# A change to a kernel

A Trainium2 kernel in raw Bass. Each change is traced through the code before it is run; then its result is given, and at the end why.

## The inputs

From the reference program:

~~~python
kernel_name = 'mk_cond_resid_d4_seqx_r2_8e0f27'
~~~

The reference program's inputs, by name, type and shape:

~~~text
x: float32 [4, 1024, 512]
cond_1024: float32 [4, 512]
L0_cond_Wx: float32 [512, 512]
L0_cond_Wh: float32 [512, 512]
L0_cond_b: float32 [512]
L1_cond_conv_b: float32 [512]
L1_cond_Wp: float32 [512, 128]
L1_cond_bp: float32 [128]
L1_cond_Ws: float32 [512, 64]
L1_cond_bs: float32 [64]
L1_cond_A_log: float32 [64]
L1_cond_dt_log: float32 [64]
L1_cond_Wo: float32 [64, 512]
L1_cond_bo: float32 [512]
L2_cond_Wx: float32 [512, 2048]
L2_cond_Wh: float32 [512, 2048]
L2_cond_b: float32 [2048]
L3_cond_base_layer: float32 [512, 512]
L3_cond_w1: float32 [512, 512]
L3_cond_b1: float32 [512]
L3_cond_w2: float32 [512, 8192]
L3_cond_b2: float32 [8192]
L3_cond_ln_g: float32 [512]
L3_cond_ln_b: float32 [512]
~~~

## The kernel

This version passes the check below. Parts that the changes do not touch are left out, as marked.

~~~python
import numpy as np
import concourse.bass as bass
from concourse import mybir
from contextlib import ExitStack
F32 = mybir.dt.float32
F16 = mybir.dt.float16
U32 = mybir.dt.uint32
ALU = mybir.AluOpType
ACT = mybir.ActivationFunctionType
AX = mybir.AxisListType
RMAX = bass.bass_isa.ReduceOp.max
P = 128
NB, T, D = 4, 1024, 512
CT = 32
NCH = T // CT
TOK = NB * CT
KB = D // P
QC = 32
NQ = P // QC
G = 4
GB = G * KB
NS = 64
TAPS = 4
RANK = 8
LN_EPS = 1e-5
H_SCALE = 4096.0
R_SCALE = 8192.0
NH = 2
HB = KB // NH
HG = G * HB
HW = HG * QC
RW = KB * QC
LO = 16
XS = 2 * LO
PIECES = [(a, a + 4) for a in range(0, CT, 4)]
W2C = 2048
W2G = 2 * D * RANK // W2C
W2N = W2G * KB
WQ = W2C // NQ
DP = WQ // RANK
W2BUFS = 3
VROWS = 56
XT_STEP = 4
HALO_STEP = 14
OUT_STEPS = [11, 28, 29, 30]
OUT_FREE_STEP = 8
SSM_MMS = [("u", TAPS - 1, b) for b in range(KB)] + [(c, k, b) for c in "BC" for k in range(TAPS) for b in range(KB)]
SSM_CUTS = [0, 7, 14, 22, 30, 30, 36]
EXP_STEP = 2
SERIES_STEP = 3
CT_STEP = 6
L0_STEPS = [6, 7, 8, 10]
X1_STEP = 6
WO_STEP = 9
X2_STEP = 10
HOLD_STEPS = [31]
HS = CT * NB // 2
HT = HS // 2
LOG1P = (1.9999999998028126, 0.66666679307440023, 0.39998690902876916, 0.28620722106320493, 0.21393250697162652, 0.24413067815745709)
ARRIVE_STEP = 20
L2_STEP = 12
W1_STEP = 1
GELU_STEP = 2
W2_STEPS = [5 + -(-5 * q // 4) for q in range(W2N)]
LMAX_STEP = 5
LMAX_W = 1024
LMAX_N = KB * G * D // LMAX_W
LSCALE_STEP = LMAX_STEP + LMAX_N
LSPLIT_STEP = LSCALE_STEP + 3
H0_STEPS = [LSPLIT_STEP + G * (k + 1) for k in range(KB)]
WPK_STEP = 3
CB_STEP = 9
SSM_PREP_STEP = CT - 1
LAYER_STEP = CT
FIRST_HOLD = 6
def chunk_work(i):
    return dict(rnn=0 <= i < NCH, l0=i >= 0 and i + 1 < NCH, l0_after=i >= 0 and i + 2 < NCH, mid=1 <= i <= NCH,
                lstm=2 <= i <= NCH + 1, out=3 <= i <= NCH + 2)
FIRST_FULL, LAST_FULL = 4, NCH - 3
assert (LAST_FULL + 1 - FIRST_FULL) % 2 == 0
HEAD = list(range(0, FIRST_FULL))
TAIL = list(range(LAST_FULL + 1, NCH + 3))
def resid_stack_kernel(nc, x, cond, l0_Wx, l0_Wh, l0_b, conv_b, Wp, bp, Ws, bs, A_log, dt_log, Wo, bo,
                       l2_Wx, l2_Wh, l2_b, base, w1, b1, w2, b2, ln_g, ln_b, out):
    ctx = ExitStack()
    with ctx:
        def sb(name, shape, dt=F32):
            return ctx.enter_context(nc.sbuf_tensor(name, shape, dt))
        def pb(name):
            return ctx.enter_context(nc.psum_tensor(name, [P, 512], F32))
        def sem(name):
            return ctx.enter_context(nc.semaphore(name))
        stage = sb("stage", [P, 3 * 2048])
        def reuse(at):
            return stage[:, at * KB * TOK:(at + 1) * KB * TOK]
        whl = sb("lstm_Wh_parts", [P, KB, NH, 2, NQ, HW], F16)
        whr = sb("rnn_Wh_parts", [P, KB, 2, NQ, RW], F16)
        wxl = sb("lstm_Wx", [P, KB, G * D])
# ... lines 99 to 108 left out
        b_rnn, b_lstm, b_conv, b_out, b1T, ln_gT, ln_bT = [vecT[:, a:a + w] for a, w in
            ((16, KB), (20, GB), (36, KB), (40, KB), (44, KB), (48, KB), (52, KB))]
# ... lines 111 to 116 left out
        b_lsc = sb("b_lstm_scaled", [P, NH, G, HB])
# ... lines 118 to 126 left out
        xscale = sb("lstm_in_scale", [P, 2])
        lgate = sb("lstm_gate_scale", [P, 2])
        lmax = sb("lstm_max_pieces", [P, LMAX_N])
        def hidden(v):
            return v.rearrange("p (b t n) -> p b t n", b=KB, t=CT)
        HALO = TAPS - 1
# ... lines 133 to 139 left out
        xl = [sb(f"lstm_in_{e}", [P, CT, GB, NB]) for e in range(2)]
        hl = sb("lstm_h_scaled", [P, KB, CT, NB])
        x3s = [sb("x3_scaled_0", [P, KB, CT, NB])[:, :, :, :], hidden(reuse(5))]
        orow = sb("out_rows", [P, D])
        hrs = sb("rnn_h_parts", [P, KB, LO + NB], F16)
        hls = sb("lstm_h_parts", [P, KB, LO + NB], F16)
        tr_r = [sb(f"rnn_sums_{e}", [P, KB, XS + NB]) for e in range(2)]
        tr = [[sb(f"lstm_sums_{h}{e}", [P, HG, XS + NB]) for e in range(2)] for h in range(NH)]
        gate = [sb(f"lstm_gates_2c{h}", [P, G + 1, HB * NB]) for h in range(NH)]
        cell = [t[:, G, :] for t in gate]
        prod = [sb(f"lstm_ig_fc{h}", [P, 2, HB * NB]) for h in range(NH)]
        o_s = [sb(f"lstm_o_scaled{h}", [P, HB * NB]) for h in range(NH)]
        tc = [sb(f"lstm_tanh_c{h}", [P, HB * NB]) for h in range(NH)]
        zabs, zmax, ez, den, rden, sr, qr, bt, drive, pol_a, pol_b, st_ = [
            stage[:, 3 * 512 + HS * q:3 * 512 + HS * (q + 1)] for q in range(12)]
        wpk = stage[:, 6 * 512:10 * 512].rearrange("p (k b c) -> p k b c", k=TAPS, b=KB)
        wo2 = stage[:, 10 * 512:11 * 512]
        y, ct = [stage[:, 11 * 512 + TOK * q:11 * 512 + TOK * (q + 1)].rearrange("p (h q) -> p h q", h=2) for q in range(2)]
        states = st_.rearrange("p (t n) -> p t n", n=2)
        st0 = sb("state0", [P, 2])
        spw = sb("softplus_work", [P, 9, 2])
        whl32 = wxl
# ... lines 162 to 169 left out
        crow, lnc, lnq = [t[0:NB, :, :, :].rearrange("p b t n -> p (b t n)") for t in (x2, x2s[0], x3s[0])]
        stat = sb("ln_stat", [NB, 8])
        aeT = sb("aeT", [P, KB, QC])
        hmT = sb("hmT", [P, KB, QC])
        hm_arg = sb("hm_arg", [P, KB, QC])
        psL0, psL1, psR, psOut, psX, psS, psA, psB = [pb(n) for n in
            ("ps_lstm0", "ps_lstm1", "ps_rnn", "ps_out", "ps_x", "ps_ssm", "ps_lstm_in_a", "ps_lstm_in_b")]
        psL = (psL0, psL1)
        arg_r = psR[:, RW:RW + KB * NB].rearrange("p (g n) -> p g n", n=NB)
        arg = [psL0[:, HW + h * HG * NB:HW + (h + 1) * HG * NB].rearrange("p (g n) -> p g n", n=NB) for h in range(NH)]
        psI = (psA, psB)
        cell_p = [psL1[:, HW:HW + HB * NB], psR[:, RW + KB * NB:RW + KB * NB + HB * NB]]
        d_rnnw, d_rnnx, d_x0, d_rows, d_crow, d_lstmw, d_w1, d_wx, d_ssm, d_xab, d_base, d_b2 = [sem(n) for n in
            ("d_rnnw", "d_rnnx", "d_x0", "d_rows", "d_crow", "d_lstmw", "d_w1", "d_wx", "d_ssm", "d_xab", "d_base", "d_b2")]
        d_w2 = [sem(f"d_w2_{q}") for q in range(W2BUFS)]
        q_id, q_vec, q_cleared = [sem(n) for n in ("q_id", "vec_chain", "cleared")]
        (rows_mm, x0_mm, x0_t, xr0_mm, rmax, rmax_all, r_scaled, r_hi, r_split, rnn_h0_mm, ln_var, ln_std, ln_rows, ln_mm, ln_t,
         w1_mm, hm_t, hm_ready, w2_mm, xw_ready, lmax_s, lmax_all, l_scaled, l_src, l_hi, l_split, lstm_h0_mm, ab_exp,
         ssm_consts, layer_mm, layer_ready, wpk_ready, cb_mm, cb_ready, lmax_row, lmax_top) = [sem(n) for n in (
# ... lines 189 to 206 left out
        block = ctx.enter_context(nc.Block())
        def rows(w):
            return w.rearrange("(k p) n -> p k n", p=P)
        def pipeline(eng, body):
            for i in range(NCH + 3):
                body(i, i % 2, i, chunk_work(i), chunk_work(i - 1))
        def next_chunk(eng, name):
            eng.wait_ge(go[name], 1)
            eng.sem_clear(go[name])
        @block.sync
        def _(sp):
            x_v = x.rearrange("n (i t) d -> i n t d", t=CT)
            out_v = out.rearrange("n (i t) d -> i n t d", t=CT)
            def load_w2(q):
                g, k = q // KB, q % KB
                sp.dma_start(w2s[q % W2BUFS], w2[P * k:P * (k + 1), W2C * g:W2C * (g + 1)]).then_inc(d_w2[q % W2BUFS], 16)
            sp.dma_start(xrow[:, :], x_v[0]).then_inc(d_x0, 16)
            sp.dma_start(whr32, rows(l0_Wh)).then_inc(d_rnnw, 16)
            sp.dma_start(wxr[:, :, :], rows(l0_Wx)).then_inc(d_rnnx, 16)
            sp.wait_ge(d_rows, 16 * 12)
            sp.dma_start(w1s, rows(w1)).then_inc(d_w1, 16)
            sp.dma_start(wp[:, :, :], rows(Wp)).then_inc(d_ssm, 16)
            sp.dma_start(ws[:, :, :], rows(Ws)).then_inc(d_ssm, 16)
            for h in range(2):
                sp.dma_start(wo2[NS * h:NS * (h + 1), :], Wo[:, :]).then_inc(d_ssm, 16)
            sp.dma_start(whl32[:, :, :], rows(l2_Wh)).then_inc(d_lstmw, 16)
            for q in range(W2BUFS - 1):
                load_w2(q)
            def body(i, par, known, w, p):
                S, S_last = sets[par], sets[1 - par]
                if known == 1:
                    sp.wait_ge(l_split, NH * KB * G)
                    sp.wait_ge(lstm_h0_mm, KB)
                    sp.dma_start(wxl[:, :, :], rows(l2_Wx)).then_inc(d_wx, 16)
                if w["l0_after"]:
                    sp.wait_ge(S["xT_mm"], 1)
                    sp.dma_start(xrow[:, :], x_v[i + 2]).then_inc(S["next_x_arrived"], 16)
                if known == 0:
                    sp.wait_ge(r_split, KB)
                    sp.wait_ge(rnn_h0_mm, 1)
                    for q in range(W2BUFS - 1, W2N):
                        if q >= W2BUFS:
                            sp.wait_ge(w2_mm, q - W2BUFS + 1)
                        load_w2(q)
                    sp.dma_start(baseI, rows(base)).then_inc(d_base, 16)
                    sp.wait_ge(w1_mm, 1)
                    for e, dst in ((0, xab[:, :, :]), (1, xbb)):
                        sp.wait_ge(xw_ready, W2G // 2 * (e + 1))
                        for q in range(NQ):
                            for n in range(NB):
                                sp.dma_start(dst[:, n, :].rearrange("r (a q d) -> r a q d", q=NQ, d=DP)[:, :, q, :],
                                             xw[QC * q + n:QC * q + n + 1, e, :, :, :]).then_inc(d_xab, 16)
                if p["out"]:
                    sp.wait_ge(S_last["out_stored"], 16 * NB)
                sp.wait_ge(arrive, 4)
                sp.sem_clear(set_range[1 - par])
                sp.sem_clear(arrive)
                for e in go.values():
                    sp.sem_inc(e, 1)
                if w["out"]:
                    sp.wait_ge(S["out_ready"], 1)
                    for n in range(NB):
                        sp.dma_start(out_v[i - 3, n], orow[CT * n:CT * (n + 1), :]).then_inc(S["out_stored"], 16)
# ... lines 270 to 272 left out
        def _(pool):
            nc.gpsimd.memset(ident[:, :], 0.0).then_inc(q_id, 1)
            pool.wait_ge(q_id, 1)
            nc.gpsimd.affine_select(out=ident[:, :], in_=ident[:, :], compare_op=ALU.not_equal, fill=1.0, base=0,
                                    pattern=[[-1, P]], channel_multiplier=1).then_inc(q_id, 1)
            pool.wait_ge(q_id, 2)
            nc.gpsimd.memset(ct, 0.0).then_inc(q_id, 1)
            pool.wait_ge(q_id, 3)
            pool.wait_ge(rmax, 1)
            nc.gpsimd.partition_all_reduce(wmaxa[:, 0:1], wmax[:, 0:1], P, RMAX).then_inc(rmax_all, 1)
            def body(_i, par, known, w, p):
                S, S_last = sets[par], sets[1 - par]
                n = [0]
                def step(ins):
                    n[0] += 1
                    ins.then_inc(S["pool_done"], 1)
                    pool.wait_ge(S["pool_done"], n[0])
                Q = nc.gpsimd
                def fill(s):
                    for h in range(NH):
                        if s >= 2:
                            pool.wait_ge(S[f"lstm_summed{h}"], s - 1)
                        elif p["lstm"]:
                            pool.wait_ge(S_last[f"lstm_summed{h}"], CT - 1 + s)
                        Q.tensor_copy(tr[h][s % 2][:, :, XS:XS + NB],
                                      xl[par][:, s, h * HG:(h + 1) * HG, :]).then_inc(S[f"lstm_in_ready{h}"], 1)
                def fill_rnn(s):
                    if s >= 2:
                        pool.wait_ge(S["rnn_summed"], s - 1)
                    else:
                        if p["rnn"]:
                            pool.wait_ge(S_last["rnn_summed"], CT - 1 + s)
                        if s == 0 and p["l0"]:
                            pool.wait_ge(S_last["l0_ready"], KB)
                        if s == 0 and known == 0:
                            pool.wait_ge(x0_t, 1 + KB)
                    Q.tensor_copy(tr_r[s % 2][:, :, XS:XS + NB], xr[par][:, :, s, :]).then_inc(S["rnn_x_filled"], 1)
                def x1_piece(a, z, par=par, S=S):
                    pool.wait_ge(S["rnn_tanh"], z)
                    Q.tensor_tensor(x1T[par][:, :, HALO + a:HALO + z, :], xT[par][:, :, a:z, :], hr[:, :, a:z, :], ALU.add
                                    ).then_inc(S["x1_ready"], 1)
                def x3_piece(a, z, par=par, S=S):
                    for h in range(NH):
                        pool.wait_ge(S[f"lstm_h_ready{h}"], z)
                    Q.tensor_tensor(x3s[par][:, :, a:z, :], x2s[par][:, :, a:z, :], hl[:, :, a:z, :], ALU.add
                                    ).then_inc(S["x3_ready"], 1)
                if w["lstm"]:
                    pool.wait_ge(S_last["l2_ready"], GB)
                if w["rnn"]:
                    fill_rnn(0)
# ... lines 323 to 351 left out
        def _(act):
# ... lines 353 to 372 left out
            act.dma_start(xrow[:, :], x.rearrange("n (i t) d -> i n t d", t=CT)[1]).then_inc(x_arrived, 16)
            nc.scalar.activation(stat[:, 6:7], stat[:, 2:3], ACT.Tanh).then_inc(ln_std, 1)
            act.wait_ge(r_scaled, 1)
            for k in range(KB):
                nc.scalar.activation(whr[:, k, 0, :, :].rearrange("p j (b c) -> p j b c", b=KB),
                                     whr32[:, k, :].rearrange("p (b j c) -> p j b c", b=KB, c=QC),
                                     ACT.Identity, scale=wscale[:, 0:1]).then_inc(r_hi, 1)
            act.wait_ge(r_scaled, 2)
            for m in range(KB):
                act.wait_ge(xr0_mm, m // 2 + 1)
                nc.scalar.activation(xr[0][:, m, :, :], (psA, psB)[m // 2][:, TOK * m:TOK * (m + 1)].rearrange("p (t n) -> p t n", n=NB),
                                     ACT.Identity, bias=b_rsc[:, m:m + 1], scale=xscale_r[:, :]).then_inc(x0_t, 1)
            gate_scale = act.alloc_register("gate_scale")
            rnn_scale = act.alloc_register("rnn_scale")
            act.reg_load(rnn_scale, unscale[0:1, 0:1].bitcast(U32))
            A = nc.scalar
            def body(_i, par, known, w, p):
                S, S_last = sets[par], sets[1 - par]
                def hidden_layer():
                    act.wait_ge(hm_t, 1)
                    for m in range(KB):
                        A.activation(hmT[:, m, 0:NB], hm_arg[:, m, 0:NB], ACT.Gelu, bias=b1T[:, m:m + 1]).then_inc(hm_ready, 1)
                def low_rank_rows(g):
                    act.wait_ge(w2_mm, KB * (g + 1))
                    A.activation(xw[:, g // (W2G // 2), :, g % (W2G // 2), :],
                                 (psB, psOut)[g % 2][:, 0:WQ].rearrange("p (d r) -> p r d", r=RANK), ACT.Copy).then_inc(xw_ready, 1)
                def lstm_weights(u):
                    k, g = u // G, u % G
                    src = whl32[:, k, g * D:(g + 1) * D]
                    if u == 0:
                        act.wait_ge(l_scaled, 1)
                    A.activation(src, src, ACT.Identity, scale=lgate[:, g // (G - 1):g // (G - 1) + 1]).then_inc(l_src, 1)
                    act.wait_ge(l_src, u + 1)
                    for h in range(NH):
                        A.activation(whl[:, k, h, 0, :, g * HB * QC:(g + 1) * HB * QC].rearrange("p j (b c) -> p j b c", b=HB),
                                     src.rearrange("p (h b j c) -> p h j b c", h=NH, b=HB, j=NQ)[:, h], ACT.Copy).then_inc(l_hi, 1)
                def gates(h, s):
                    act.wait_ge(S[f"lstm_summed{h}"], s + 1)
                    A.activation(gate[h][:, 0:G, :].rearrange("p g q -> p (g q)"), psL0[:, HW + h * HG * NB:HW + (h + 1) * HG * NB],
                                 ACT.Tanh, scale=gate_scale).then_inc(S[f"lstm_gated{h}"], 1)
                def out_gate(h, s):
                    act.wait_ge(S[f"lstm_gated{h}"], s + 1)
                    A.activation(o_s[h][:, :], gate[h][:, 2, :], ACT.Copy, scale=H_SCALE, bias=H_SCALE)
                def tanh_cell(h, s):
                    act.wait_ge(S[f"lstm_cell{h}"], s + 1)
                    A.activation(tc[h][:, :], cell_p[h], ACT.Tanh, scale=0.5).then_inc(S[f"lstm_tanhc{h}"], 1)
                for s in range(CT):
                    if w["lstm"]:
                        gates(0, s)
                        out_gate(0, s)
                        gates(1, s)
                        tanh_cell(0, s)
                        out_gate(1, s)
                        tanh_cell(1, s)
                    if s == 0 and p["rnn"]:
                        act.wait_ge(S_last["x1_ready"], len(PIECES))
                    if w["rnn"]:
                        act.wait_ge(S["rnn_summed"], s + 1)
                        A.activation(hr[:, :, s, :], arg_r, ACT.Tanh, scale=rnn_scale).then_inc(S["rnn_tanh"], 1)
                    if s == ARRIVE_STEP:
                        act.sem_inc(arrive, 1)
                    if known == 0:
# ... lines 435 to 440 left out
                        if WPK_STEP <= s < WPK_STEP + TAPS * KB // 2:
                            if s == WPK_STEP:
                                act.wait_ge(d_ssm, 16 * 4)
                            for u in range(2 * (s - WPK_STEP), 2 * (s - WPK_STEP + 1)):
                                k, b = u // KB, u % KB
                                A.activation(wpk[:, k, b, :], wp[:, b, :], ACT.Copy, scale=condT[:, b, k:k + 1]).then_inc(wpk_ready, 1)
                        if s == SSM_PREP_STEP - 1:
                            A.activation(spw[:, 0, :], ab, ACT.Abs).then_inc(ab_exp, 1)
# ... lines 449 to 463 left out
                    if w["mid"]:
                        if s == EXP_STEP:
                            act.wait_ge(S["b_mm"], 1)
                            A.activation(zabs, psS[:, 0:HS], ACT.Abs, bias=b_BC[:, 0:1]).then_inc(S["act_done"], 1)
                            act.wait_ge(S["act_done"], 1)
                            A.activation(ez, zabs, ACT.Exp, scale=-1.0).then_inc(S["exp_ready"], 1)
                        if s == EXP_STEP + 1:
                            A.activation(zmax, psS[:, 0:HS], ACT.Relu, bias=b_BC[:, 0:1]).then_inc(S["exp_ready"], 1)
                        if s == CT_STEP:
                            if known == 1:
                                act.wait_ge(q_id, 3)
                            act.wait_ge(S["c_mm"], 1)
                            for h in range(2):
                                own = slice(NS * h, NS * (h + 1))
                                A.activation(ct[own, h, :], psB[own, 0:HS], ACT.Tanh, bias=b_BC[own, 1:2]).then_inc(S["ct_ready"], 1)
                        if X2_STEP <= s < X2_STEP + 2:
                            act.wait_ge(S["wo_mm"], 1)
                            for b in range(2 * (s - X2_STEP), 2 * (s - X2_STEP + 1)):
                                A.activation(x2[:, b, :, :], psX[:, TOK * b:TOK * (b + 1)].rearrange("p (t n) -> p t n", n=NB),
                                             ACT.Identity, bias=b_out[:, b:b + 1]).then_inc(S["x2_ready"], 1)
                        if s == X2_STEP + 2:
                            act.wait_ge(S["x2_ready"], KB)
                            if p["lstm"]:
                                act.wait_ge(S_last["x3_ready"], len(PIECES))
                            A.activation(x2s[1 - par], x2[:, :, :, :], ACT.Copy, scale=2 * H_SCALE)
                        if L2_STEP < s <= L2_STEP + GB:
                            u = s - L2_STEP - 1
                            g, b = u // KB, u % KB
                            h, hb = b // HB, b % HB
                            act.wait_ge(S["l2_mm"], u + 1)
                            A.activation(xl[1 - par][:, :, h * HG + g * HB + hb, :],
                                         psI[b % 2][:, TOK * b:TOK * (b + 1)].rearrange("p (t n) -> p t n", n=NB), ACT.Identity,
                                         bias=b_lsc[:, h, g, hb:hb + 1],
                                         scale=xscale[:, g // (G - 1):g // (G - 1) + 1]).then_inc(S["l2_ready"], 1)
                    if p["out"] and s == OUT_FREE_STEP:
                        act.wait_ge(S_last["out_stored"], 16 * NB)
                    if w["out"] and s == OUT_STEPS[-1] + 1:
                        act.wait_ge(S["out_mm"], 1)
                        A.activation(orow[:, :], psOut[:, :], ACT.Copy, scale=0.5 / H_SCALE).then_inc(S["out_ready"], 1)
                next_chunk(act, "act")
            pipeline(act, body)
        @block.vector
        def _(vec):
            n = [0]
            def prep(ins, wait=True):
                n[0] += 1
                ins.then_inc(q_vec, 1)
                if wait:
                    vec.wait_ge(q_vec, n[0])
            V = nc.vector
            CLEAR = [hrs[:, :, :], hls[:, :, :], cell[0], cell[1], st0[:, :], x1T[0][:, :, :, :], psL0[:, :], psL1[:, :], psR[:, :],
# ... lines 515 to 524 left out
            prep(V.reduce_sum(stat[:, 4:5], lnq[:, :], axis=AX.X))
            V.tensor_scalar(stat[:, 2:3], stat[:, 4:5], 1.0 / D, LN_EPS, ALU.mult, ALU.add).then_inc(ln_var, 1)
            vec.wait_ge(d_rnnw, 16)
            V.tensor_reduce(wmax[:, 0:1], whr32.rearrange("p k n -> p (k n)"), AX.X, ALU.max, apply_absolute_value=True).then_inc(rmax, 1)
            def scales(e, hs):
                prep(V.tensor_scalar(wpow[:, e:e + 1], wmaxa[:, e:e + 1], 1e-18, None, ALU.max))
                prep(V.tensor_scalar(wpow[:, e:e + 1].bitcast(U32), wpow[:, e:e + 1].bitcast(U32), 0x7F800000, None, ALU.bitwise_and))
                prep(V.tensor_scalar(wscale[:, e:e + 1].bitcast(U32), wpow[:, e:e + 1].bitcast(U32), 0x7F800000, None, ALU.bitwise_xor))
                prep(V.tensor_scalar(wscale[:, e:e + 1], wscale[:, e:e + 1], 4096.0, None, ALU.mult), wait=False)
                prep(V.tensor_scalar(unscale[:, e:e + 1], wpow[:, e:e + 1], 0.5 / 4096.0 / hs, None, ALU.mult))
# ... lines 535 to 538 left out
            scales(0, R_SCALE)
            V.tensor_scalar(xscale_r[:, :], wscale[:, 0:1], R_SCALE, None, ALU.mult).then_inc(r_scaled, 1)
            vec.wait_ge(r_scaled, 1)
            prep(V.tensor_scalar(cond_r[:, :, 0:NB], condT, xscale_r[:, :], None, ALU.mult))
            V.tensor_scalar(b_rsc[:, :], b_rnn, xscale_r[:, :], None, ALU.mult).then_inc(r_scaled, 1)
            prep(V.tensor_scalar(cond_l[:, :, 0:NB], condT, 2 * H_SCALE, None, ALU.mult), wait=False)
            vec.wait_ge(ln_std, 1)
            prep(V.reciprocal(stat[:, 5:6], stat[:, 3:4]))
            V.tensor_scalar(lnc[:, :], lnc[:, :], stat[:, 5:6], None, ALU.mult).then_inc(ln_rows, 1)
            for k in range(KB):
                src = whr32[:, k, :].rearrange("p (b j c) -> p j b c", b=KB, c=QC)
# ... lines 550 to 556 left out
            for k in range(KB):
                V.tensor_scalar(aeT[:, k, 0:NB], psS[:, 64 + NB * k:64 + NB * (k + 1)], ln_gT[:, k:k + 1], ln_bT[:, k:k + 1],
                                ALU.mult, ALU.add).then_inc(ln_t, 1)
            def prepare(r):
                if r == W1_STEP:
                    vec.wait_ge(w1_mm, 1)
                    V.transpose(hm_arg[:, :, :], psB[:, 0:RW].rearrange("p (g c) -> p g c", c=QC)).then_inc(hm_t, 1)
                if LMAX_STEP <= r < LMAX_STEP + LMAX_N:
                    u = r - LMAX_STEP
                    if u == 0:
                        vec.wait_ge(d_lstmw, 16)
                    prep(V.tensor_reduce(lmax[:, u:u + 1], whl32[:, :, :].rearrange("p k n -> p (k n)")[:, LMAX_W * u:LMAX_W * (u + 1)],
                                         AX.X, ALU.max, apply_absolute_value=True), wait=(u == LMAX_N - 1))
                    if u == LMAX_N - 1:
                        V.tensor_reduce(wmax[:, 1:2], lmax[:, :], AX.X, ALU.max).then_inc(lmax_s, 1)
                if r == LSCALE_STEP:
                    vec.wait_ge(lmax_row, 1)
                    V.tensor_reduce(wmaxa[0:1, 1:2], psL1[0:1, 0:P], AX.X, ALU.max).then_inc(lmax_top, 1)
                if r == LSCALE_STEP + 1:
                    vec.wait_ge(lmax_all, 1)
                    prep(V.tensor_copy(wmaxa[:, 1:2], psL1[:, P:P + 1]))
                    scales(1, H_SCALE)
                if r == LSCALE_STEP + 2:
                    prep(V.tensor_scalar(lgate[:, 0:1], wscale[:, 1:2], 0.25, None, ALU.mult), wait=False)
                    V.tensor_scalar(lgate[:, 1:2], wscale[:, 1:2], 0.5, None, ALU.mult).then_inc(l_scaled, 1)
                    vec.wait_ge(l_scaled, 1)
                    prep(V.tensor_scalar(xscale[:, 1:2], wscale[:, 1:2], H_SCALE, None, ALU.mult), wait=False)
                    prep(V.tensor_scalar(xscale[:, 0:1], wscale[:, 1:2], 0.5 * H_SCALE, None, ALU.mult))
                    for g in range(G):
                        prep(V.tensor_scalar(b_lsc[:, :, g, :], b_lstm[:, g * KB:(g + 1) * KB].rearrange("p (h b) -> p h b", h=NH),
                                             xscale[:, g // (G - 1):g // (G - 1) + 1], None, ALU.mult), wait=(g == G - 1))
                if LSPLIT_STEP < r <= LSPLIT_STEP + KB * G:
                    u = r - LSPLIT_STEP - 1
                    k, g = u // G, u % G
                    s4 = whl32[:, k, g * D:(g + 1) * D].rearrange("p (h b j c) -> p h j b c", h=NH, b=HB, j=NQ)
                    hi0, lo0, hi1, lo1 = [whl[:, k, h, e, :, g * HB * QC:(g + 1) * HB * QC].rearrange("p j (b c) -> p j b c", b=HB)
                                          for h in range(NH) for e in range(2)]
                    vec.wait_ge(l_hi, NH * u + 1)
                    V.tensor_tensor(lo0, s4[:, 0], hi0, ALU.subtract).then_inc(l_split, 1)
                    vec.wait_ge(l_hi, NH * u + 2)
                    V.tensor_tensor(lo1, s4[:, 1], hi1, ALU.subtract).then_inc(l_split, 1)
                if r == CB_STEP + 1:
                    vec.wait_ge(cb_mm, 1)
                    V.tensor_tensor(b_BC[:, :], nvec[:, 0:2], psL0[:, 0:2], ALU.add).then_inc(cb_ready, 1)
                if SSM_PREP_STEP <= r < SSM_PREP_STEP + 4:
                    a_exp, a_max, a_den, a_s, a_q, a_0, a_1 = [spw[:, q, :] for q in range(1, 8)]
                    if r == SSM_PREP_STEP:
                        vec.wait_ge(ab_exp, 2)
                        prep(V.tensor_scalar(a_max, ab, 0.0, None, ALU.max), wait=False)
                        prep(V.tensor_scalar(a_den, a_exp, 2.0, None, ALU.add))
                        prep(V.reciprocal(a_den, a_den))
# ... lines 608 to 617 left out
                    if r == SSM_PREP_STEP + 3:
# ... lines 619 to 621 left out
                        prep(V.memset(decay[:, :], 1.0))
                        V.tensor_scalar(decay[:, :], decay[:, :], decay1[:, :], None, ALU.mult).then_inc(ssm_consts, 1)
                if r == LAYER_STEP:
                    vec.wait_ge(d_base, 16)
                    vec.wait_ge(q_id, 2)
                    for b in range(KB):
                        d = baseI[:, b, P * b:P * (b + 1)]
                        prep(V.scalar_tensor_tensor(out=d, in0=ident[:, :], scalar=2.0, in1=d, op0=ALU.mult, op1=ALU.add), wait=(b == KB - 1))
                if r > LAYER_STEP and (r - LAYER_STEP) % 2 == 1:
                    u = (r - LAYER_STEP) // 2
# ... lines 632 to 634 left out
            def body(_i, par, known, w, p):
                S, S_last = sets[par], sets[1 - par]
                n = [0]
                def mark(ins):
                    n[0] += 1
                    ins.then_inc(S["vec_done"], 1)
                    return n[0]
                def half(t, h):
                    return t[:, h * HB:(h + 1) * HB]
                def transpose(h, s):
                    if known == 2 and s == 0:
                        vec.wait_ge(lstm_h0_mm, KB)
                    vec.wait_ge(S[f"lstm_mm{h}"], s + 1)
                    return mark(V.transpose(tr[h][s % 2][:, :, 0:QC], psL[h][:, 0:HW].rearrange("p (g c) -> p g c", c=QC)))
                def reduce(h, s, at):
                    vec.wait_ge(S["vec_done"], at)
                    three = tr[h][s % 2][:, :, :].rearrange("p g (s n) -> p g s n", n=NB)[:, :, 0:XS // NB + 1:LO // NB, :]
                    V.tensor_reduce(arg[h], three.rearrange("p g s n -> p g n s"), AX.X, ALU.add
                                    ).then_inc(S[f"lstm_summed{h}"], 1)
                def products(h, s):
                    vec.wait_ge(S[f"lstm_gated{h}"], s + 1)
                    return mark(V.scalar_tensor_tensor(out=prod[h][:, :, :], in0=gate[h][:, 0:2, :], scalar=1.0,
                                                       in1=gate[h][:, G - 1:G + 1, :], op0=ALU.add, op1=ALU.mult))
                def new_cell(h, at):
                    vec.wait_ge(S["vec_done"], at)
                    V.scalar_tensor_tensor(out=cell_p[h], in0=prod[h][:, 1, :], scalar=0.5, in1=prod[h][:, 0, :],
                                           op0=ALU.mult, op1=ALU.add).then_inc(S[f"lstm_cell{h}"], 1)
                def keep_cell(h):
                    return mark(V.scalar_tensor_tensor(out=cell[h], in0=prod[h][:, 1, :], scalar=0.5, in1=prod[h][:, 0, :],
                                                       op0=ALU.mult, op1=ALU.add))
                def next_x_filled(h, s):
                    if s + 1 < CT:
                        vec.wait_ge(S[f"lstm_in_ready{h}"], s + 2)
                def tanh_done(h, s):
                    vec.wait_ge(S[f"lstm_tanhc{h}"], s + 1)
                o3 = [t[:, :].rearrange("p (b n) -> p b n", b=HB) for t in o_s]
                t3 = [t[:, :].rearrange("p (b n) -> p b n", b=HB) for t in tc]
                def h_part(h, s):
                    return mark(V.tensor_tensor(half(hl, h)[:, :, s, :], o3[h], t3[h], ALU.mult))
                def hi_part(h):
                    return mark(V.tensor_tensor(half(hls, h)[:, :, 0:NB], o3[h], t3[h], ALU.mult))
                def lo_part(h, s, at):
                    vec.wait_ge(S["vec_done"], at)
                    V.tensor_tensor(half(hls, h)[:, :, LO:LO + NB], half(hl, h)[:, :, s, :], half(hls, h)[:, :, 0:NB], ALU.subtract
                                    ).then_inc(S[f"lstm_h_ready{h}"], 1)
                def ssm_stage(s, part):
                    if s == SERIES_STEP and part == 0:
                        vec.wait_ge(S["exp_ready"], 1)
                        m_den[0] = mark(V.tensor_scalar(den, ez, 2.0, None, ALU.add))
                    if s == SERIES_STEP and part == 2:
                        vec.wait_ge(S["vec_done"], m_den[0])
                        mark(V.reciprocal(rden[:, 0:HT], den[:, 0:HT]))
                    if s == SERIES_STEP + 1 and part == 0:
                        m_den[0] = mark(V.reciprocal(rden[:, HT:HS], den[:, HT:HS]))
                    if s == SERIES_STEP + 1 and part == 2:
                        vec.wait_ge(S["vec_done"], m_den[0])
                        at = mark(V.tensor_tensor(sr, ez, rden, ALU.mult))
                        vec.wait_ge(S["vec_done"], at)
                        m_q[0] = mark(V.tensor_tensor(qr, sr, sr, ALU.mult))
                    if s == SERIES_STEP + 2 and part == 0:
                        vec.wait_ge(S["vec_done"], m_q[0])
                        m_p[0] = mark(V.tensor_scalar(pol_a, qr, LOG1P[5], None, ALU.mult))
                    if s == SERIES_STEP + 2 and part == 2:
                        series(pol_b, pol_a, LOG1P[4], qr)
                        series(pol_a, pol_b, LOG1P[3], qr)
                    if s == SERIES_STEP + 3 and part == 0:
                        series(pol_b, pol_a, LOG1P[2], qr)
                    if s == SERIES_STEP + 3 and part == 2:
                        series(pol_a, pol_b, LOG1P[1], qr)
                        series(pol_b, pol_a, LOG1P[0], sr)
                    if s == SERIES_STEP + 4 and part == 0:
                        vec.wait_ge(S["exp_ready"], 2)
                        vec.wait_ge(S["vec_done"], m_p[0])
                        m_p[0] = mark(V.tensor_tensor(bt, pol_b, zmax, ALU.add))
                    if s == SERIES_STEP + 4 and part == 2:
                        vec.wait_ge(S["vec_done"], m_p[0])
                        at = mark(V.scalar_tensor_tensor(out=drive, in0=psS[:, HS:2 * HS], scalar=b_u, in1=bt, op0=ALU.add, op1=ALU.mult))
                        vec.wait_ge(S["vec_done"], at)
                        scan(0)
                    if s == SERIES_STEP + 5 and part == 0:
                        m_p[0] = scan(1)
                    if s == SERIES_STEP + 5 and part == 2:
                        vec.wait_ge(S["vec_done"], m_p[0])
                        vec.wait_ge(S["ct_ready"], 2)
                        mark(V.tensor_copy(st0[:, :], states[:, CT - 1, :]))
                        V.scalar_tensor_tensor(out=y, in0=st_.rearrange("p (h q) -> p h q", h=1).to_broadcast([P, 2, HS]),
                                               scalar=spt[:, 1:2], in1=ct, op0=ALU.mult, op1=ALU.mult).then_inc(S["y_ready"], 1)
                def series(out_, in_, c, x_):
                    vec.wait_ge(S["vec_done"], m_p[0])
                    m_p[0] = mark(V.scalar_tensor_tensor(out=out_, in0=in_, scalar=c, in1=x_, op0=ALU.add, op1=ALU.mult))
                def scan(j):
                    dv = drive.rearrange("p (t n) -> p t n", n=2)
                    return mark(V.tensor_tensor_scan(states[:, :, j], decay[:, :], dv[:, :, j], st0[:, j:j + 1], ALU.mult, ALU.add))
                m_den, m_q, m_p = [0], [0], [0]
                def transpose_rnn(s):
                    if known == 0 and s == 0:
                        vec.wait_ge(rnn_h0_mm, 1)
                    vec.wait_ge(S["rnn_x_filled"], s + 1)
                    vec.wait_ge(S["rnn_mm"], s + 1)
                    return mark(V.transpose(tr_r[s % 2][:, :, 0:QC], psR[:, 0:RW].rearrange("p (g c) -> p g c", c=QC)))
                def reduce_rnn(s, at):
                    vec.wait_ge(S["vec_done"], at)
                    three = tr_r[s % 2][:, :, :].rearrange("p g (s n) -> p g s n", n=NB)[:, :, 0:XS // NB + 1:LO // NB, :]
                    V.tensor_reduce(arg_r, three.rearrange("p g s n -> p g n s"), AX.X, ALU.add).then_inc(S["rnn_summed"], 1)
                def rnn_hi(S_, s):
                    vec.wait_ge(S_["rnn_tanh"], s + 1)
                    V.tensor_scalar(hrs[:, :, 0:NB], hr[:, :, s, :], R_SCALE, None, ALU.mult).then_inc(S_["rnn_h_hi"], 1)
                def rnn_lo(S_, s):
                    vec.wait_ge(S_["rnn_h_hi"], s + 1)
                    V.scalar_tensor_tensor(out=hrs[:, :, LO:LO + NB], in0=hr[:, :, s, :], scalar=R_SCALE, in1=hrs[:, :, 0:NB],
                                           op0=ALU.mult, op1=ALU.subtract).then_inc(S_["rnn_h_ready"], 1)
# ... lines 746 to 749 left out
                if carried:
                    rnn_hi(S_last, CT - 1)
                for s in range(CT):
                    if s == ARRIVE_STEP:
                        vec.sem_inc(arrive, 1)
                    if w["mid"] and not w["lstm"]:
                        ssm_stage(s, 0)
                    if w["lstm"]:
                        at = transpose(0, s)
                        if s == 0 and carried:
                            rnn_lo(S_last, CT - 1)
                        reduce(0, s, at)
                        at = transpose(1, s)
                        p_at = products(0, s)
                        reduce(1, s, at)
                        new_cell(0, p_at)
                        if w["rnn"]:
                            r_at = transpose_rnn(s)
                        p_at = products(1, s)
                        tanh_done(0, s)
                        h_part(0, s)
                        next_x_filled(0, s)
                        at = hi_part(0)
                        new_cell(1, p_at)
                        lo_part(0, s, at)
                        if w["mid"]:
# ... lines 776 to 805 left out
        def _(pe):
            mm = nc.tensor.matmul
            def hold(n, bank=psS):
                for _ in range(n):
                    mm(bank[:, 3 * TOK:4 * TOK], ident[:, :], ident[:, :], start=True, stop=True)
# ... lines 811 to 833 left out
            def light(r):
                s = r % CT
                if r < CT:
                    return (r > 0 and s not in (XT_STEP, CB_STEP) and r not in W2_STEPS and r not in H0_STEPS
                            and s not in L0_STEPS)
                return s == X2_STEP + 1
# ... lines 840 to 902 left out
            def body(_i, par, known, w, p):
                S, S_last = sets[par], sets[1 - par]
                for s in range(CT):
# ... lines 906 to 911 left out
                        def products(h, k, parts=(0, 1)):
                            for e in parts:
                                for j in range(NQ):
                                    ins = mm(psL[h][QC * j:QC * j + LO + NB, 0:HW], hls[:, k, :], whl[:, k, h, e, j, :],
                                             start=(k == 0 and e == 0), stop=(k == KB - 1 and e == 1), tile_position=(0, QC * j))
                            return ins
# ... lines 918 to 978 left out
                    if w["mid"] and s < len(SSM_CUTS) - 1:
# ... lines 980 to 985 left out
                        for q in range(SSM_CUTS[s], SSM_CUTS[s + 1]):
# ... lines 987 to 989 left out
                            for h in range(2):
                                o_ = dict(u=psS[NS * h:NS * (h + 1), HS:2 * HS], B=psS[NS * h:NS * (h + 1), 0:HS],
                                          C=psB[NS * h:NS * (h + 1), 0:HS])[c]
# ... lines 993 to 1021 left out
                        for b in range(KB):
                            last = mm(psX[:, TOK * b:TOK * (b + 1)].rearrange("p (t h n) -> p h t n", h=2, n=2), wo2[:, P * b:P * (b + 1)],
                                      y.rearrange("p h (t n) -> p h t n", n=2), start=False, stop=(b == KB - 1))
                        last.then_inc(S["wo_mm"], 1)
                    if w["mid"] and L2_STEP <= s < L2_STEP + GB:
                        u = s - L2_STEP
                        g, b = u // KB, u % KB
                        if u == 0:
                            if known == 1:
                                pe.wait_ge(d_wx, 16)
                            pe.wait_ge(S["x2_ready"], KB)
                            if w["l0"]:
                                pe.wait_ge(S["l0_ready"], KB)
                        if u >= 2:
                            pe.wait_ge(S["l2_ready"], u - 1)
                        for k in range(KB):
                            w_ = wxl[:, k, g * D + P * b:g * D + P * (b + 1)]
                            last = mm(psI[b % 2][:, TOK * b:TOK * (b + 1)], w_, x2[:, k, :, :].rearrange("p t n -> p (t n)"),
                                      start=(k == 0), stop=(k == KB - 1))
# ... lines 1041 to 1043 left out
def x_transpose(mm, xrow, psX, ident, b):
    w_ = xrow[:, P * b:P * (b + 1)]
    return mm(psX[:, TOK * b:TOK * (b + 1)], w_, ident[:, :], start=True, stop=True)
def rnn_in(mm, wxr, xT, psI, m, k):
    w_ = wxr[:, k, P * m:P * (m + 1)]
    return mm(psI[:, TOK * m:TOK * (m + 1)], w_, xT[:, k, :, :].rearrange("p t n -> p (t n)"),
              start=(k == 0), stop=(k == KB - 1))
N_CLEAR = 13
_INS = ['x', 'cond_1024', 'L0_cond_Wx', 'L0_cond_Wh', 'L0_cond_b', 'L1_cond_conv_b', 'L1_cond_Wp', 'L1_cond_bp',
# ... lines 1053 to 1055 left out
def kernel(**inputs):
# ... lines 1057 to 1060 left out
    for name in _INS:
        a = np.ascontiguousarray(inputs[name])
        arrays[f"in_{name}"] = a
        args.append(nc.dram_tensor(f"in_{name}", a.shape, mybir.dt.from_np(a.dtype), kind="ExternalInput").ap())
    out = nc.dram_tensor("out_0", (NB, T, D), F32, kind="ExternalOutput").ap()
# ... lines 1066 to 1069 left out
~~~

## The check

Each version is built for the chip and then run in the instruction-level simulator with its race detector on. The run must end, and the outputs must be finite and agree with the reference within bounds. A version can fail by a data race, a semaphore race, a deadlock, NaN or inf, wrong values, a read of memory that it has not written, or a refusal by the build. The simulator fills memory that was never written with NaN and refuses most reads of bytes that still belong to an earlier tile.

## Change 1, to the kernel above

~~~diff
--- before.py
+++ after.py
@@ -19,6 +19,8 @@
 NQ = P // QC
 G = 4
 GB = G * KB
+GATES = [0, 1, 3, 2]
+GATE_COLS = [(0, 2, 0), (2, 3, 3), (3, 4, 2)]
 NS = 64
 TAPS = 4
 RANK = 8
@@ -29,6 +31,7 @@
 HB = KB // NH
 HG = G * HB
 HW = HG * QC
+HO = (G - 1) * HB
 RW = KB * QC
 LO = 16
 XS = 2 * LO
@@ -146,7 +149,8 @@
         tr_r = [sb(f"rnn_sums_{e}", [P, KB, XS + NB]) for e in range(2)]
         tr = [[sb(f"lstm_sums_{h}{e}", [P, HG, XS + NB]) for e in range(2)] for h in range(NH)]
         gate = [sb(f"lstm_gates_2c{h}", [P, G + 1, HB * NB]) for h in range(NH)]
-        cell = [t[:, G, :] for t in gate]
+        arg_o = [sb(f"lstm_o_arg{h}", [P, HB * NB]) for h in range(NH)]
+        cell = [t[:, G - 1, :] for t in gate]
         prod = [sb(f"lstm_ig_fc{h}", [P, 2, HB * NB]) for h in range(NH)]
         o_s = [sb(f"lstm_o_scaled{h}", [P, HB * NB]) for h in range(NH)]
         tc = [sb(f"lstm_tanh_c{h}", [P, HB * NB]) for h in range(NH)]
@@ -176,7 +180,7 @@
             ("ps_lstm0", "ps_lstm1", "ps_rnn", "ps_out", "ps_x", "ps_ssm", "ps_lstm_in_a", "ps_lstm_in_b")]
         psL = (psL0, psL1)
         arg_r = psR[:, RW:RW + KB * NB].rearrange("p (g n) -> p g n", n=NB)
-        arg = [psL0[:, HW + h * HG * NB:HW + (h + 1) * HG * NB].rearrange("p (g n) -> p g n", n=NB) for h in range(NH)]
+        arg = [psL0[:, HW + h * HO * NB:HW + (h + 1) * HO * NB].rearrange("p (g n) -> p g n", n=NB) for h in range(NH)]
         psI = (psA, psB)
         cell_p = [psL1[:, HW:HW + HB * NB], psR[:, RW + KB * NB:RW + KB * NB + HB * NB]]
         d_rnnw, d_rnnx, d_x0, d_rows, d_crow, d_lstmw, d_w1, d_wx, d_ssm, d_xab, d_base, d_b2 = [sem(n) for n in
@@ -229,7 +233,8 @@
             sp.dma_start(ws[:, :, :], rows(Ws)).then_inc(d_ssm, 16)
             for h in range(2):
                 sp.dma_start(wo2[NS * h:NS * (h + 1), :], Wo[:, :]).then_inc(d_ssm, 16)
-            sp.dma_start(whl32[:, :, :], rows(l2_Wh)).then_inc(d_lstmw, 16)
+            for a, z, b in GATE_COLS:
+                sp.dma_start(whl32[:, :, a * D:z * D], rows(l2_Wh)[:, :, b * D:(b + z - a) * D]).then_inc(d_lstmw, 16)
             for q in range(W2BUFS - 1):
                 load_w2(q)
             def body(i, par, known, w, p):
@@ -237,7 +242,8 @@
                 if known == 1:
                     sp.wait_ge(l_split, NH * KB * G)
                     sp.wait_ge(lstm_h0_mm, KB)
-                    sp.dma_start(wxl[:, :, :], rows(l2_Wx)).then_inc(d_wx, 16)
+                    for a, z, b in GATE_COLS:
+                        sp.dma_start(wxl[:, :, a * D:z * D], rows(l2_Wx)[:, :, b * D:(b + z - a) * D]).then_inc(d_wx, 16)
                 if w["l0_after"]:
                     sp.wait_ge(S["xT_mm"], 1)
                     sp.dma_start(xrow[:, :], x_v[i + 2]).then_inc(S["next_x_arrived"], 16)
@@ -291,9 +297,9 @@
                 def fill(s):
                     for h in range(NH):
                         if s >= 2:
-                            pool.wait_ge(S[f"lstm_summed{h}"], s - 1)
+                            pool.wait_ge(S[f"lstm_summed{h}"], 2 * (s - 1))
                         elif p["lstm"]:
-                            pool.wait_ge(S_last[f"lstm_summed{h}"], CT - 1 + s)
+                            pool.wait_ge(S_last[f"lstm_summed{h}"], 2 * (CT - 1 + s))
                         Q.tensor_copy(tr[h][s % 2][:, :, XS:XS + NB],
                                       xl[par][:, s, h * HG:(h + 1) * HG, :]).then_inc(S[f"lstm_in_ready{h}"], 1)
                 def fill_rnn(s):
@@ -401,18 +407,22 @@
                     src = whl32[:, k, g * D:(g + 1) * D]
                     if u == 0:
                         act.wait_ge(l_scaled, 1)
-                    A.activation(src, src, ACT.Identity, scale=lgate[:, g // (G - 1):g // (G - 1) + 1]).then_inc(l_src, 1)
+                    A.activation(src, src, ACT.Identity, scale=lgate[:, g // 2 * (G - 1 - g):g // 2 * (G - 1 - g) + 1]).then_inc(l_src, 1)
                     act.wait_ge(l_src, u + 1)
                     for h in range(NH):
                         A.activation(whl[:, k, h, 0, :, g * HB * QC:(g + 1) * HB * QC].rearrange("p j (b c) -> p j b c", b=HB),
                                      src.rearrange("p (h b j c) -> p h j b c", h=NH, b=HB, j=NQ)[:, h], ACT.Copy).then_inc(l_hi, 1)
                 def gates(h, s):
-                    act.wait_ge(S[f"lstm_summed{h}"], s + 1)
-                    A.activation(gate[h][:, 0:G, :].rearrange("p g q -> p (g q)"), psL0[:, HW + h * HG * NB:HW + (h + 1) * HG * NB],
+                    act.wait_ge(S[f"lstm_summed{h}"], 2 * s + 1)
+                    A.activation(gate[h][:, 0:G - 1, :].rearrange("p g q -> p (g q)"),
+                                 psL0[:, HW + h * HO * NB:HW + (h + 1) * HO * NB],
                                  ACT.Tanh, scale=gate_scale).then_inc(S[f"lstm_gated{h}"], 1)
                 def out_gate(h, s):
-                    act.wait_ge(S[f"lstm_gated{h}"], s + 1)
-                    A.activation(o_s[h][:, :], gate[h][:, 2, :], ACT.Copy, scale=H_SCALE, bias=H_SCALE)
+                    act.wait_ge(S[f"lstm_summed{h}"], 2 * s + 2)
+                    A.activation(gate[h][:, G, :], arg_o[h][:, :],
+                                 ACT.Tanh, scale=gate_scale).then_inc(S[f"lstm_gated{h}"], 1)
+                    act.wait_ge(S[f"lstm_gated{h}"], 2 * s + 2)
+                    A.activation(o_s[h][:, :], gate[h][:, G, :], ACT.Copy, scale=H_SCALE, bias=H_SCALE)
                 def tanh_cell(h, s):
                     act.wait_ge(S[f"lstm_cell{h}"], s + 1)
                     A.activation(tc[h][:, :], cell_p[h], ACT.Tanh, scale=0.5).then_inc(S[f"lstm_tanhc{h}"], 1)
@@ -494,7 +504,7 @@
                             A.activation(xl[1 - par][:, :, h * HG + g * HB + hb, :],
                                          psI[b % 2][:, TOK * b:TOK * (b + 1)].rearrange("p (t n) -> p t n", n=NB), ACT.Identity,
                                          bias=b_lsc[:, h, g, hb:hb + 1],
-                                         scale=xscale[:, g // (G - 1):g // (G - 1) + 1]).then_inc(S["l2_ready"], 1)
+                                         scale=xscale[:, g // 2 * (G - 1 - g):g // 2 * (G - 1 - g) + 1]).then_inc(S["l2_ready"], 1)
                     if p["out"] and s == OUT_FREE_STEP:
                         act.wait_ge(S_last["out_stored"], 16 * NB)
                     if w["out"] and s == OUT_STEPS[-1] + 1:
@@ -564,7 +574,7 @@
                 if LMAX_STEP <= r < LMAX_STEP + LMAX_N:
                     u = r - LMAX_STEP
                     if u == 0:
-                        vec.wait_ge(d_lstmw, 16)
+                        vec.wait_ge(d_lstmw, 16 * len(GATE_COLS))
                     prep(V.tensor_reduce(lmax[:, u:u + 1], whl32[:, :, :].rearrange("p k n -> p (k n)")[:, LMAX_W * u:LMAX_W * (u + 1)],
                                          AX.X, ALU.max, apply_absolute_value=True), wait=(u == LMAX_N - 1))
                     if u == LMAX_N - 1:
@@ -583,8 +593,8 @@
                     prep(V.tensor_scalar(xscale[:, 1:2], wscale[:, 1:2], H_SCALE, None, ALU.mult), wait=False)
                     prep(V.tensor_scalar(xscale[:, 0:1], wscale[:, 1:2], 0.5 * H_SCALE, None, ALU.mult))
                     for g in range(G):
-                        prep(V.tensor_scalar(b_lsc[:, :, g, :], b_lstm[:, g * KB:(g + 1) * KB].rearrange("p (h b) -> p h b", h=NH),
-                                             xscale[:, g // (G - 1):g // (G - 1) + 1], None, ALU.mult), wait=(g == G - 1))
+                        prep(V.tensor_scalar(b_lsc[:, :, g, :], b_lstm[:, GATES[g] * KB:(GATES[g] + 1) * KB].rearrange("p (h b) -> p h b", h=NH),
+                                             xscale[:, g // 2 * (G - 1 - g):g // 2 * (G - 1 - g) + 1], None, ALU.mult), wait=(g == G - 1))
                 if LSPLIT_STEP < r <= LSPLIT_STEP + KB * G:
                     u = r - LSPLIT_STEP - 1
                     k, g = u // G, u % G
@@ -645,16 +655,25 @@
                     if known == 2 and s == 0:
                         vec.wait_ge(lstm_h0_mm, KB)
                     vec.wait_ge(S[f"lstm_mm{h}"], s + 1)
-                    return mark(V.transpose(tr[h][s % 2][:, :, 0:QC], psL[h][:, 0:HW].rearrange("p (g c) -> p g c", c=QC)))
+                    return mark(V.transpose(tr[h][s % 2][:, 0:HO, 0:QC],
+                                            psL[h][:, 0:HO * QC].rearrange("p (g c) -> p g c", c=QC)))
+                def transpose_o(h, s):
+                    return mark(V.transpose(tr[h][s % 2][:, HO:HG, 0:QC],
+                                            psL[h][:, HO * QC:HW].rearrange("p (g c) -> p g c", c=QC)))
                 def reduce(h, s, at):
                     vec.wait_ge(S["vec_done"], at)
-                    three = tr[h][s % 2][:, :, :].rearrange("p g (s n) -> p g s n", n=NB)[:, :, 0:XS // NB + 1:LO // NB, :]
+                    three = tr[h][s % 2][:, 0:HO, :].rearrange("p g (s n) -> p g s n", n=NB)[:, :, 0:XS // NB + 1:LO // NB, :]
                     V.tensor_reduce(arg[h], three.rearrange("p g s n -> p g n s"), AX.X, ALU.add
                                     ).then_inc(S[f"lstm_summed{h}"], 1)
+                def reduce_o(h, s, at):
+                    vec.wait_ge(S["vec_done"], at)
+                    three = tr[h][s % 2][:, HO:HG, :].rearrange("p g (s n) -> p g s n", n=NB)[:, :, 0:XS // NB + 1:LO // NB, :]
+                    V.tensor_reduce(arg_o[h][:, :].rearrange("p (g n) -> p g n", n=NB), three.rearrange("p g s n -> p g n s"),
+                                    AX.X, ALU.add).then_inc(S[f"lstm_summed{h}"], 1)
                 def products(h, s):
-                    vec.wait_ge(S[f"lstm_gated{h}"], s + 1)
+                    vec.wait_ge(S[f"lstm_gated{h}"], 2 * s + 1)
                     return mark(V.scalar_tensor_tensor(out=prod[h][:, :, :], in0=gate[h][:, 0:2, :], scalar=1.0,
-                                                       in1=gate[h][:, G - 1:G + 1, :], op0=ALU.add, op1=ALU.mult))
+                                                       in1=gate[h][:, G - 2:G, :], op0=ALU.add, op1=ALU.mult))
                 def new_cell(h, at):
                     vec.wait_ge(S["vec_done"], at)
                     V.scalar_tensor_tensor(out=cell_p[h], in0=prod[h][:, 1, :], scalar=0.5, in1=prod[h][:, 0, :],
@@ -756,13 +775,17 @@
                         ssm_stage(s, 0)
                     if w["lstm"]:
                         at = transpose(0, s)
+                        o_at = transpose_o(0, s)
                         if s == 0 and carried:
                             rnn_lo(S_last, CT - 1)
                         reduce(0, s, at)
+                        reduce_o(0, s, o_at)
                         at = transpose(1, s)
                         p_at = products(0, s)
+                        o_at = transpose_o(1, s)
                         reduce(1, s, at)
                         new_cell(0, p_at)
+                        reduce_o(1, s, o_at)
                         if w["rnn"]:
                             r_at = transpose_rnn(s)
                         p_at = products(1, s)
@@ -1028,7 +1051,7 @@
                         g, b = u // KB, u % KB
                         if u == 0:
                             if known == 1:
-                                pe.wait_ge(d_wx, 16)
+                                pe.wait_ge(d_wx, 16 * len(GATE_COLS))
                             pe.wait_ge(S["x2_ready"], KB)
                             if w["l0"]:
                                 pe.wait_ge(S["l0_ready"], KB)
~~~

### Trace

1. The diff, in order.
 - Constants: `GATES`, `GATE_COLS` and `HO = 6` added.
 - Buffers: new SBUF `arg_o[h]`, `[P, 8]`. `cell` moves from gate row 4 to row 3. `arg[h]` in psL0 shrinks to 24 columns each.
 - sync: the l2_Wh and l2_Wx loads become three DMAs each (d_lstmw, d_wx).
 - pool: `fill` thresholds on lstm_summed are doubled.
 - ACT: lgate/xscale index is `g // 2 * (G - 1 - g)`. `gates` writes three rows. `out_gate` gets its own Tanh from arg_o into gate row 4.
 - DVE: d_lstmw wait becomes 48, b_lsc uses `GATES`, transpose and reduce are split, `products` reads rows 2:4, and the step order changes.
 - PE: d_wx wait becomes 48.

2. Gate order. `(0,2,0),(2,3,3),(3,4,2)` sends source blocks 0,1 to 0,1, source 3 to 2, and source 2 to 3. The order becomes i, f, g, o, matching `GATES = [0,1,3,2]`. The old scale index g//3 gave 1 only for source gate 3. The new index gives g=0: 0; g=1: 0·2=0; g=2: 1·1=1; g=3: 1·0=0. The tanh gate still gets 0.5 and the rest 0.25. whl, wxl, xl and b_lsc all use the new position, and b_lsc reads its bias from column block `GATES[g]`. The four agree.

3. DMA slices. Destinations of widths 1024, 512 and 512 columns cover 0..2047 exactly once, and the sources also cover it once. Completion is 3·16 = 48, and both printed waits ask for 48, so no partial count is accepted. The wxl reload still follows `l_split` and `lstm_h0_mm`.

4. Shapes. psL[h] columns are (g, b, c): groups 0..5 are columns 0..191 and groups 6,7 are 192..255. `transpose` takes `[P,6,32]` into tr groups 0:6, and `transpose_o` takes `[P,2,32]` into 6:8. The reduce picks s = 0, 4, 8 of 9, that is columns 0-3, 16-19 and 32-35, as before. arg[0] is psL0 256..279 and arg[1] is 280..303, inside the 512-column bank. `gates` reads 24 columns into rows 0:3 (24 columns). arg_o holds 2·4 = 8. Everything is fp32. The SBUF growth is 64 bytes per partition.

5. Does `products` read the right rows? in0 is rows 0:2 (i, f) and in1 is `G-2:G`, rows 2:4 (g, cell). Thus prod row 0 is (i+1)·g and row 1 is (f+1)·cell. `keep_cell` and the CLEAR list go through `cell[h]`, now row 3, so the first cell read is of cleared bytes. Row 4 is written by the new Tanh before the Copy reads it. Rows 0:3 and row 4 are disjoint from the cell row.

6. Semaphore lstm_summed. Per step and half, DVE increments twice, reduce and then reduce_o. s=0: `gates` needs 1, `out_gate` needs 2. s=15: 31 and 32. s=31: 63 and 64. Pool `fill(s)` for s=2 waits 2, step 0 fully summed; for s=31 it waits 60, which is step 29. From the last chunk, s=0 waits 62 (step 30) and s=1 waits 64 (step 31). The x columns of groups 6,7 are therefore not refilled before reduce_o read them.

7. Semaphore lstm_gated. ACT increments at `gates` (2s+1) and at the o Tanh (2s+2). `products` waits 2s+1: at s=1 that is 3, and only 2 exist before step 1's `gates`. The Copy waits 2s+2, after its own Tanh. Each semaphore has one incrementing engine, and the Trainium skill's PSUM page states that ScalarE and VectorE queues are strict FIFO, so the thresholds are unambiguous.

8. vec_done counts. With h=1: `at` = N from transpose(1), p_at = N+1, o_at = N+2. reduce(1) waits N, new_cell(0) waits N+1, reduce_o(1) waits N+2. Python evaluates them in this order, so p_at is not overwritten before new_cell(0). For h=0, at and o_at are consecutive and waited on separately. The later `p_at = products(1, s)` feeds only new_cell(1).

9. Can ACT and DVE meet in psL0? `gates(0)` reads psL0 after reduce(0). transpose_o(0), which reads psL0, is issued before reduce(0), so the FIFO places it first. After reduce(0), DVE runs reduce_o(0), SBUF to SBUF, then transpose(1) on psL1. The next psL0 write is reduce(1), behind `products(0)`, which waits gated0 ≥ 2s+1, so `gates(0)` is finished. `gates(1)` then reads psL0 while DVE runs new_cell(0) on psL1, reduce_o(1) in SBUF and transpose_rnn on psR. No overlap.

10. psL1: transpose_o(1) reads it before new_cell(0) writes cell_p[0]; both are DVE. `tanh_cell(0)` reads psL1 only after lstm_cell0, and nothing printed on DVE after new_cell(0) in that step touches psL1 before `tanh_done(0, s)`. Had transpose_o(1) followed new_cell(0), the banks would meet; its place before rules that out.

11. Against PE: matmuls of step s+1 rewrite psL0/psL1 from hls, which lo_part(0, s) supplies, behind `tanh_done(0, s)`. On ACT, tanh_cell(0) stands behind `gates(1, s)`, so the last ACT read of psL0 is over. `out_gate(1, s)` may run later, beside PE, but reads arg_o in SBUF. The exact PE waits (906 to 978) are left out; the DVE transposes precede lo_part in any case.

12. arg_o reuse. reduce_o(h, s+1) rewrites arg_o[h] that out_gate(h, s) reads. out_gate(0, s) precedes tanh_cell(0, s) on ACT, and DVE waited tanhc0 ≥ s+1 in step s. out_gate(1, s) precedes tanh_cell(1, s); its `tanh_done(1, s)` and half 1's h_part are within left-out lines, but matmul step s+1 needs half 1 of hls, so it precedes lstm_mm of s+1. The RAW on o_s for h_part uses the same tanhc wait behind the Copy.

13. Does ACT's order lock against DVE? gates(0) needs reduce(0); out_gate(0) needs reduce_o(0), issued before `products(0)` waits. gates(1) needs reduce(1), after `products(0)`, which needs only gates(0). tanh_cell(0) needs new_cell(0). out_gate(1) needs reduce_o(1), issued before transpose_rnn and `products(1)`. `products(1)` needs gated1 ≥ 2s+1, already given by gates(1). No cycle.

14. Weighing. Unseen lines could hold another wait on lstm_summed or lstm_gated at the old counts; the printed code shows none. The riskiest new access is transpose_o(1)'s psL1 read beside the cell tanh, closed by its place before `new_cell(0, p_at)`. The forecast is a pass.

Verdict before the run: it passes the check (chance of passing: 86 in 100).

### Result

The version passed the check.

## Why change 1 passed

A near version failed with a data race:

~~~text
PsumBankConflict: PSUM bank conflict (core 0): Activation READ(ps_lstm0) and the earlier DVE WRITE(ps_lstm0) both use PSUM bank 0, partitions 0-31, and nothing orders them: the earlier instruction is DVE instruction #424 and engine Activation is only synchronized with DVE instructions through #423.
Prior Instruction I-30314 : DVE TensorReduce wait:S[vec_done_0]>=2 out=[dt.float32@ps_lstm0_set+280:[[512, 128], [1, 8]]] in=[dt.float32@lstm_sums_00_set+216:[[288, 128], [36, 2], [1, 4], [16, 3]]] op=AluOpType.add axis=AxisListType.X  update:S[lstm_summed0_0]++1
[cut]
~~~

From that version to this one (the hunks that bear on the fault; one other is left out):

~~~diff
--- before.py
+++ after.py
@@ -150,4 +150,5 @@
         tr = [[sb(f"lstm_sums_{h}{e}", [P, HG, XS + NB]) for e in range(2)] for h in range(NH)]
         gate = [sb(f"lstm_gates_2c{h}", [P, G + 1, HB * NB]) for h in range(NH)]
+        arg_o = [sb(f"lstm_o_arg{h}", [P, HB * NB]) for h in range(NH)]
         cell = [t[:, G - 1, :] for t in gate]
         prod = [sb(f"lstm_ig_fc{h}", [P, 2, HB * NB]) for h in range(NH)]
@@ -415,9 +416,9 @@
                     act.wait_ge(S[f"lstm_summed{h}"], 2 * s + 1)
                     A.activation(gate[h][:, 0:G - 1, :].rearrange("p g q -> p (g q)"),
-                                 psL0[:, HW + h * HG * NB:HW + (h * HG + HO) * NB],
+                                 psL0[:, HW + h * HO * NB:HW + (h + 1) * HO * NB],
                                  ACT.Tanh, scale=gate_scale).then_inc(S[f"lstm_gated{h}"], 1)
                 def out_gate(h, s):
                     act.wait_ge(S[f"lstm_summed{h}"], 2 * s + 2)
-                    A.activation(gate[h][:, G, :], psL0[:, HW + (h * HG + HO) * NB:HW + (h + 1) * HG * NB],
+                    A.activation(gate[h][:, G, :], arg_o[h][:, :],
                                  ACT.Tanh, scale=gate_scale).then_inc(S[f"lstm_gated{h}"], 1)
                     act.wait_ge(S[f"lstm_gated{h}"], 2 * s + 2)
@@ -660,11 +661,14 @@
                     return mark(V.transpose(tr[h][s % 2][:, HO:HG, 0:QC],
                                             psL[h][:, HO * QC:HW].rearrange("p (g c) -> p g c", c=QC)))
-                def reduce(h, s, at, a=0, z=HO):
+                def reduce(h, s, at):
                     vec.wait_ge(S["vec_done"], at)
-                    three = tr[h][s % 2][:, a:z, :].rearrange("p g (s n) -> p g s n", n=NB)[:, :, 0:XS // NB + 1:LO // NB, :]
-                    V.tensor_reduce(arg[h][:, a:z, :], three.rearrange("p g s n -> p g n s"), AX.X, ALU.add
+                    three = tr[h][s % 2][:, 0:HO, :].rearrange("p g (s n) -> p g s n", n=NB)[:, :, 0:XS // NB + 1:LO // NB, :]
+                    V.tensor_reduce(arg[h], three.rearrange("p g s n -> p g n s"), AX.X, ALU.add
                                     ).then_inc(S[f"lstm_summed{h}"], 1)
                 def reduce_o(h, s, at):
-                    reduce(h, s, at, HO, HG)
+                    vec.wait_ge(S["vec_done"], at)
+                    three = tr[h][s % 2][:, HO:HG, :].rearrange("p g (s n) -> p g s n", n=NB)[:, :, 0:XS // NB + 1:LO // NB, :]
+                    V.tensor_reduce(arg_o[h][:, :].rearrange("p (g n) -> p g n", n=NB), three.rearrange("p g s n -> p g n s"),
+                                    AX.X, ALU.add).then_inc(S[f"lstm_summed{h}"], 1)
                 def products(h, s):
                     vec.wait_ge(S[f"lstm_gated{h}"], 2 * s + 1)
~~~

The place most likely to break is bank 0, `psL0`. After `reduce(0, s, at)` lets `gates(0, s)` start reading it, DVE goes straight on to `reduce_o(0, s, o_at)`. Here that instruction reads `tr` and writes `arg_o[h]`, both SBUF, so DVE leaves the bank alone. DVE's next write there is `reduce(1, s, at)`, behind `products(0, s)`, whose wait `2 * s + 1` on lstm_gated means the first gate Tanh has finished.

The near version's `reduce_o` called `reduce(h, s, at, HO, HG)` and wrote groups 6 and 7 of `arg[0]` in psL0: 256 + 6·4 = 280, the `ps_lstm0_set+280` with 8 elements in the message. Its increment is the second on lstm_summed0, while `gates` waits only for the first. So Activation is synchronized through DVE #423 and the write is #424. The reading instruction is cut from the message; it is likely `gates(0, 0)`, whose columns 256 to 279 do not overlap the write.

The deciding rule is in the message and in the Trainium skill's PSUM page: two engines in one bank and quadrant must be ordered even on disjoint columns. That page measured such overlaps on trn2 as errors and wrong data. This kernel on a chip: not run.

The trace in hindsight. The forecast was right. Step 9 decided it: `reduce_o(0), SBUF to SBUF` keeps DVE out of psL0 while `gates(0)` reads. Step 14 ranked transpose_o(1) on psL1 as riskiest; the near run shows the `reduce_o` destination was the sharper point, which step 9 had closed. The recounts hold: 63 and 64 at s=31, 48 for the DMA waits, 256..279 and 280..303. Steps 11 and 12 rested partly on left-out lines (PE waits, half 1's tail). The pass settles those doubts for the simulator.

To carry over. When one reduction on a PSUM bank is split in two and the reader is released after the first part, check that the second part's write is in another bank or quadrant, in SBUF, or ordered behind the reader, since unordered accesses to disjoint columns of one bank and quadrant still collide.
